# First attention block: the angle computation moved to a direct arcsine form, with weight splitting and elementwise work redistributed over Pool, ScalarE and VectorE

A Trainium2 kernel in raw Bass, reviewed for correctness before it was run.

## The reference

~~~python
import numpy as np
import jax
import jax.numpy as jnp
def _softmax(x, axis=-1):
    return jax.nn.softmax(x, axis=axis)
def _gelu(x):
    return jax.nn.gelu(x, approximate=True)
def _silu(x):
    return jax.nn.silu(x)
def _sigmoid(x):
    return jax.nn.sigmoid(x)
def _layernorm(x, axis=-1, eps=1e-05):
    m = jnp.mean(x, axis=axis, keepdims=True)
    v = jnp.var(x, axis=axis, keepdims=True)
    return (x - m) / jnp.sqrt(v + eps)
def _scatter_add(tgt, idx, src, axis=0):
    return tgt.at[idx].add(src)
def _segment_sum(src, seg, n):
    return jax.ops.segment_sum(src, seg, n)
kernel_name = 'mk_hybrid_d1_jaxref_r8_591ad9'
def setup_inputs(seed: int=0):
    np.random.seed(seed)
    _w = jnp.asarray
    def _L0_attn_a_setup():
        import jax, jax.numpy as jnp
        import numpy as np
        H = 128
        I = 512
        TAU = 9
        LN_EPS = 1e-12
        def _l2_normalize(x):
            n = jnp.sqrt(jnp.sum(x * x, axis=-1, keepdims=True))
            return x / jnp.maximum(n, 1e-12)
        key = jax.random.key(seed)
        k1, k2, k3, k4 = jax.random.split(key, 4)
        return {'hidden_states': jax.random.normal(k1, (4, 256, H), jnp.float32), 'ln_weight': jnp.ones((H,), jnp.float32), 'ln_bias': jnp.zeros((H,), jnp.float32), 'k_weight': 0.02 * jax.random.normal(k2, (I, H), jnp.float32), 'q_weight': 0.02 * jax.random.normal(k3, (I, H), jnp.float32), 'bias': 0.001 * jax.random.normal(k4, (H,), jnp.float32)}
    _L0_attn_a_in = _L0_attn_a_setup()
    def _L0_attn_b_setup():
        import jax, jax.numpy as jnp
        import numpy as np
        B, S, D, H = (4, 1024, 128, 16)
        HD = D // H
        def elu_feature_map(x):
            return jax.nn.elu(x) + 1.0
        key = jax.random.key(seed)
        k1, k2, k3 = jax.random.split(key, 3)
        x = jax.random.normal(k1, (B, S, D), dtype=jnp.float32)
        w_qkv = jax.random.normal(k2, (3 * D, D), dtype=jnp.float32) * D ** (-0.5)
        w_out = jax.random.normal(k3, (D, D), dtype=jnp.float32) * D ** (-0.5)
        return {'x': x, 'w_qkv': w_qkv, 'w_out': w_out}
    _L0_attn_b_in = _L0_attn_b_setup()
    def _L0_ffn_setup():
        import jax, jax.numpy as jnp
        import numpy as np
        B, S, DIM = (4, 256, 128)
        E, K, HID = (8, 2, 512)
        key = jax.random.key(seed)
        ks = jax.random.split(key, 8)
        init = lambda k, sh: jax.random.normal(k, sh, jnp.float32) * 0.02
        return {'x': jax.random.normal(ks[0], (B, S, DIM), jnp.float32), 'gate_w': init(ks[1], (DIM, E)), 'gate_b': jnp.zeros((E,), jnp.float32), 'w1': init(ks[2], (E, DIM, HID)), 'b1': jnp.zeros((E, HID), jnp.float32), 'w2': init(ks[3], (E, HID, DIM)), 'b2': jnp.zeros((E, DIM), jnp.float32), 'ws1': init(ks[4], (DIM, HID)), 'bs1': jnp.zeros((HID,), jnp.float32), 'ws2': init(ks[5], (HID, DIM)), 'bs2': jnp.zeros((DIM,), jnp.float32)}
    _L0_ffn_in = _L0_ffn_setup()
    _d = {'L0_attn_a_hidden_states': _L0_attn_a_in['hidden_states'], 'L0_attn_a_ln_weight': _L0_attn_a_in['ln_weight'], 'L0_attn_a_ln_bias': _L0_attn_a_in['ln_bias'], 'L0_attn_a_k_weight': _L0_attn_a_in['k_weight'], 'L0_attn_a_q_weight': _L0_attn_a_in['q_weight'], 'L0_attn_a_bias': _L0_attn_a_in['bias'], 'L0_attn_b_w_qkv': _L0_attn_b_in['w_qkv'], 'L0_attn_b_w_out': _L0_attn_b_in['w_out'], 'L0_ffn_gate_w': _L0_ffn_in['gate_w'], 'L0_ffn_gate_b': _L0_ffn_in['gate_b'], 'L0_ffn_w1': _L0_ffn_in['w1'], 'L0_ffn_b1': _L0_ffn_in['b1'], 'L0_ffn_w2': _L0_ffn_in['w2'], 'L0_ffn_b2': _L0_ffn_in['b2'], 'L0_ffn_ws1': _L0_ffn_in['ws1'], 'L0_ffn_bs1': _L0_ffn_in['bs1'], 'L0_ffn_ws2': _L0_ffn_in['ws2'], 'L0_ffn_bs2': _L0_ffn_in['bs2']}
    _x0 = _d['L0_attn_a_hidden_states']
    _d['L0_attn_a_hidden_states'] = jax.random.normal(jax.random.fold_in(jax.random.key(seed), 1), (8, 512, 128), dtype=_x0.dtype)
    del _x0
    return _d
def reference(L0_attn_a_hidden_states, L0_attn_a_ln_weight, L0_attn_a_ln_bias, L0_attn_a_k_weight, L0_attn_a_q_weight, L0_attn_a_bias, L0_attn_b_w_qkv, L0_attn_b_w_out, L0_ffn_gate_w, L0_ffn_gate_b, L0_ffn_w1, L0_ffn_b1, L0_ffn_w2, L0_ffn_b2, L0_ffn_ws1, L0_ffn_bs1, L0_ffn_ws2, L0_ffn_bs2):
    def _L0_attn_a_ref(hidden_states, ln_weight, ln_bias, k_weight, q_weight, bias):
        import jax, jax.numpy as jnp
        import numpy as np
        H = 128
        I = 512
        TAU = 9
        LN_EPS = 1e-12
        def _l2_normalize(x):
            n = jnp.sqrt(jnp.sum(x * x, axis=-1, keepdims=True))
            return x / jnp.maximum(n, 1e-12)
        lead_shape = hidden_states.shape[:-1]
        x = hidden_states.reshape(-1, H)
        mu = jnp.mean(x, axis=-1, keepdims=True)
        var = jnp.mean(jnp.square(x - mu), axis=-1, keepdims=True)
        x = (x - mu) * jax.lax.rsqrt(var + LN_EPS) * ln_weight + ln_bias
        Q = _l2_normalize(x)
        K = _l2_normalize(k_weight)
        s = jnp.clip(jnp.einsum('nh,ih->ni', Q, K), -1.0 + 1e-06, 1.0 - 1e-06)
        B = jnp.power(1.0 - jnp.arccos(s) / jnp.pi, TAU)
        X = jnp.einsum('ni,ih->nh', B, q_weight)
        X = _l2_normalize(X) + bias
        return X.reshape(*lead_shape, H)
    def _L0_attn_b_ref(x, w_qkv, w_out):
        import jax, jax.numpy as jnp
        import numpy as np
        B, S, D, H = (4, 1024, 128, 16)
        HD = D // H
        def elu_feature_map(x):
            return jax.nn.elu(x) + 1.0
        Bv, Sv, Dv = x.shape
        qkv = (x @ w_qkv.T).reshape(Bv, Sv, 3, H, HD)
        qkv = jnp.transpose(qkv, (2, 0, 3, 1, 4))
        q, k, v = (qkv[0], qkv[1], qkv[2])
        q = elu_feature_map(q)
        k = elu_feature_map(k)
        kv = jnp.einsum('bhsd,bhse->bhde', k, v)
        out = jnp.einsum('bhsd,bhde->bhse', q, kv)
        k_sum = k.sum(axis=2)
        normalizer = jnp.einsum('bhsd,bhd->bhs', q, k_sum)[..., None]
        normalizer = jnp.maximum(normalizer, 1e-06)
        out = (out / normalizer).transpose(0, 2, 1, 3).reshape(Bv, Sv, Dv)
        return out @ w_out.T
    def _L0_ffn_ref(x, gate_w, gate_b, w1, b1, w2, b2, ws1, bs1, ws2, bs2):
        import jax, jax.numpy as jnp
        import numpy as np
        B, S, DIM = (4, 256, 128)
        E, K, HID = (8, 2, 512)
        orig_shape = x.shape
        xf = x.reshape(-1, DIM)
        logits = xf @ gate_w + gate_b
        top_w, top_i = jax.lax.top_k(logits, K)
        gw = jax.nn.softmax(top_w, axis=-1).astype(xf.dtype)
        combine = (gw[:, :, None] * jax.nn.one_hot(top_i, E, dtype=xf.dtype)).sum(axis=1)
        out = jnp.zeros_like(xf)
        for e in range(E):
            h = jax.nn.gelu(xf @ w1[e] + b1[e], approximate=False)
            out = out + combine[:, e:e + 1] * (h @ w2[e] + b2[e])
        shared = jax.nn.gelu(xf @ ws1 + bs1, approximate=False) @ ws2 + bs2
        return (out + shared).reshape(orig_shape)
    x = L0_attn_a_hidden_states
    x = x + _L0_attn_a_ref(_layernorm(x, axis=-1), L0_attn_a_ln_weight, L0_attn_a_ln_bias, L0_attn_a_k_weight, L0_attn_a_q_weight, L0_attn_a_bias)
    x = x + _L0_ffn_ref(_layernorm(x, axis=-1), L0_ffn_gate_w, L0_ffn_gate_b, L0_ffn_w1, L0_ffn_b1, L0_ffn_w2, L0_ffn_b2, L0_ffn_ws1, L0_ffn_bs1, L0_ffn_ws2, L0_ffn_bs2)
    x = x + _L0_attn_b_ref(_layernorm(x, axis=-1), L0_attn_b_w_qkv, L0_attn_b_w_out)
    x = x + _L0_ffn_ref(_layernorm(x, axis=-1), L0_ffn_gate_w, L0_ffn_gate_b, L0_ffn_w1, L0_ffn_b1, L0_ffn_w2, L0_ffn_b2, L0_ffn_ws1, L0_ffn_bs1, L0_ffn_ws2, L0_ffn_bs2)
    return x
_drawn_inputs = setup_inputs
def setup_inputs(seed=0):
    import zlib
    import numpy as np
    out = dict(_drawn_inputs(seed))
    spreads = {'L0_attn_a_ln_weight': (1.0, 0.6),
     'L0_attn_a_ln_bias': (0.0, 0.749),
     'L0_ffn_gate_b': (0.0, 0.1),
     'L0_ffn_b1': (0.0, 0.1),
     'L0_ffn_b2': (0.0, 0.1),
     'L0_ffn_bs1': (0.0, 0.1),
     'L0_ffn_bs2': (0.0, 0.1)}
    factors = {'L0_attn_a_bias': 28.67}
    for name, (base, spread) in spreads.items():
        noise = np.random.default_rng([zlib.crc32(name.encode()), seed]).standard_normal(out[name].shape)
        drawn = base * np.exp(spread * noise) if base else spread * noise
        out[name] = jnp.asarray(drawn.astype(out[name].dtype))
    for name, factor in factors.items():
        out[name] = (out[name] * factor).astype(out[name].dtype)
    return out
~~~

## The kernel before

This version passed the check below.

Parts that the change does not touch are left out, as marked.

~~~python
from contextlib import ExitStack
import numpy as np
import concourse.bass as bass
from concourse import mybir
ALU = mybir.AluOpType
ACT = mybir.ActivationFunctionType
F32 = mybir.dt.float32
F16 = mybir.dt.float16
BF16 = mybir.dt.bfloat16
U32 = mybir.dt.uint32
I32 = mybir.dt.int32
AX = mybir.AxisListType
RMAX = bass.bass_isa.ReduceOp.max
P = 128
LN_EPS = 1e-5
HEADS, HEAD_DIM = 16, 8
E = 8
TPG = 4
GT = TPG * P
HB = 4
X_SCALE = 1024.0
ROW = 2 * P + 4
AT_DEST, AT_GATE = 2 * P, 2 * P + 2
QUARTER_PI = float(np.pi / 4)
RS_TILES = 2
RU = RS_TILES * P
def wait(engine, semaphore, value):
    if isinstance(value, int) and value <= 0:
        return
    engine.wait_ge(semaphore, value)
def settle(engine, passed):
    engine.sem_inc(passed, 1)
def steps(engine, count, unroll, parts, table=None):
    most = max(lag for lag, _ in parts)
    first = unroll * (1 + -(-max(0, most - 1) // unroll)) if unroll > 2 else 2 * -(-(most + 1) // 2)
# ... lines 36 to 57 left out
def build(nc, x_in, ln_w, ln_b, k_w, q_w, a_bias, w_qkv, w_out, gate_w, gate_b,
          w1, b1, w2, b2, ws1, bs1, ws2, bs2, out):
    B, S, D = x_in.shape
    NG = B * S // GT
    NT = NG * TPG
    TOK = NT * P
    assert D == P and S == GT
    REGION = TOK + RU
    UNITS = (2 * TOK + E * (RU - 1)) // RU
    UNITS = -(-UNITS // 4) * 4
    SPARE = UNITS - 2 * TOK // RU
    HT = NT // 2
    PADS = E + SPARE
    NA = 2 * NG
    WE = (E + 1) * HB * P
    routed = nc.dram_tensor("routed_rows", [E * REGION + SPARE * RU, ROW // 2], I32).ap()
    results = nc.dram_tensor("expert_results", [2 * TOK + PADS * RU, D], F32).ap()
    ctx = ExitStack()
    with ctx:
        def sb(name, shape, dt=F32):
            return ctx.enter_context(nc.sbuf_tensor(name, shape, dt))
        def sem(name):
            return ctx.enter_context(nc.semaphore(name))
        X = sb("X", [P, NT, D])
# ... lines 82 to 92 left out
        QT = sb("QT", [P, TOK])
        XT = QT[:].bitcast(F16).rearrange("p (g c t) -> p g c t", g=NG, c=2)
        W1H, W1L = sb("W1H", [P, WE], F16), sb("W1L", [P, WE], F16)
        W2H, W2L = sb("W2H", [P, WE], F16), sb("W2L", [P, WE], F16)
        KW, KT, QW = sb("KW", [P, HB, D]), sb("KT", [P, HB * P]), sb("QW", [P, HB, D])
        WQKV, WQKVT = sb("WQKV", [P, 3, D]), sb("WQKVT", [P, 3 * D])
        WO, WOT = sb("WO", [P, D]), sb("WOT", [P, D])
        GWT, GB = sb("GWT", [P, E]), sb("GB", [P, E])
        GS = sb("GS", [P, 2, E], F16)
        B1R, B1T = sb("B1R", [(E + 1) * HB, P]), sb("B1T", [P, (E + 1) * HB])
        B2A = sb("B2A", [E + 1, D])
        LNW, LNB = sb("LNW", [P, 1]), sb("LNB", [P, 1])
        ABIAS = sb("ABIAS", [P, D])
# ... lines 106 to 108 left out
        mask = sb("mask", [P, D + HEADS])
        iota_e, region_of = sb("iota_e", [P, 1, E]), sb("region_of", [P, E])
        chain_on = sb("chain_on", [P, E, NT // 2])
        unit_no = sb("unit_no", [P, UNITS])
        iota_i = sb("iota_i", [P, UNITS], I32)
        dest = sb("dest", [P, NT, 2], I32)
        halfneg, quarter, tiny = sb("halfneg", [P, 1]), sb("quarter", [P, 1]), sb("tiny", [P, 1])
        amax, amaxr = sb("amax", [P, 4]), sb("amaxr", [P, 4])
        scl = sb("scl", [P, 12])
        S1, S2, SG, SH = (scl[:, i:i + 1] for i in range(4))
        INV1, INV2, INVG, SB = (scl[:, i:i + 1] for i in range(4, 8))
        peaks = sb("peaks", [P, 2, NG])
        kss, krs = sb("kss", [P, HB]), sb("krs", [P, HB])
        BN = sb("BN", [P, NT, 6])
        MEAN, VAR = sb("MEAN", [P, NT]), sb("VAR", [P, NT])
        RS, VA, VB, EST = (sb(n, [P, NT]) for n in ("RS", "VA", "VB", "EST"))
        PB = sb("PB", [P, 2, HB, GT])
        quarters = PB[:].rearrange("p r b t -> p (r b t)")
        XN = quarters[:, 0:2 * GT].rearrange("p (r t d) -> p r t d", r=2, t=TPG)
        XTF = quarters[:, 2 * GT:4 * GT].rearrange("p (r t) -> p r t", r=2)
        YSQ = quarters[:, 4 * GT:6 * GT].rearrange("p (r t) -> p r t", r=2)
        RN = quarters[:, 6 * GT:8 * GT].rearrange("p (r t) -> p r t", r=2)
        SC, RR = sb("SC", [P, 4, 1024]), sb("RR", [P, 4, 1024])
        SS, RX = sb("SS", [P, 2, TPG]), sb("RX", [P, 2, TPG])
        junk = sb("junk", [P, TPG, D])
        XR = quarters.bitcast(F16).rearrange("p (t n) -> p t n", t=NT)
        XHL = carve([2 * TPG * ROW]).bitcast(F16).rearrange("p (r t c n) -> p r t c n", r=2, t=TPG, c=2)
        HF = SC
# ... lines 137 to 139 left out
        XNG = carve([2, TPG, D])
        carved[0] = parts_at
        HH = carve([2 * HB * GT // 2]).bitcast(F16).rearrange("p (r b t) -> p r b t", r=2, b=HB)
        HL = carve([2 * HB * GT // 2]).bitcast(F16).rearrange("p (r b t) -> p r b t", r=2, b=HB)
        HHF, HLF = HH.rearrange("p r b t -> p r (b t)"), HL.rearrange("p r b t -> p r (b t)")
        CBS, CT = carve([2, TPG, E + 1]), carve([2, TPG, P])[0:E + 1]
        SLQ = sb("SLQ", [P, 2, TPG, 2], U32)
        GW = sb("GW", [P, NT, 2])
        CB = sb("CB", [P, NT, E + 1])
        DD, TH = sb("DD", [P, NT]), sb("TH", [P, NT])
        IXF, SLF = sb("IXF", [P, NT, 2]), sb("SLF", [P, NT, 2])
        PM = sb("PM", [P, NT, E], BF16)
        D1 = sb("D1", [P, E, HT])
        CN, CNI, NTI = sb("CN", [P, E]), sb("CNI", [P, E], I32), sb("NTI", [P, E], I32)
        PADF, PADI = sb("PADF", [P, E]), sb("PADI", [P, E], I32)
        NTF, CUM, JUMP = sb("NTF", [P, E]), sb("CUM", [P, E]), sb("JUMP", [P, E])
        UE, UR, UM = sb("UE", [P, UNITS]), sb("UR", [P, UNITS]), sb("UM", [P, UNITS])
        URI = sb("URI", [P, UNITS], I32)
        UW, UB = sb("UW", [P, UNITS], I32), sb("UB", [P, UNITS], I32)
        routing_at = carved[0]
        LG, MX = carve([NT, E]), carve([NT, 8])
        IX = carve([NT, 8]).bitcast(U32)
        OH, CB2, EX, PLACE = carve([2, HT, E]), carve([2, HT, E]), carve([E, HT]), carve([HT, E])
        SLT = CB2
        assert carved[0] <= NA * 1024, carved[0]
        carved[0] = routing_at
        XG = carve([4 * ROW]).bitcast(F16).rearrange("p (u r n) -> p u r n", u=4, r=RS_TILES)
        XT2 = carve([2 * RU]).bitcast(F16).rearrange("p (u c t) -> p u c t", u=2, c=2)
        YT = carve([4, RS_TILES, D])
        DST = sb("DST", [P, 4, RS_TILES], U32)
        GI = sb("GI", [P, 4, RS_TILES])
        YG = RR
        assert carved[0] <= NA * 1024, carved[0]
        carved[0] = parts_at
        QF, KF = carve([2, GT]), carve([2, TPG, D])
        QP, KP = carve([2, GT]), carve([2, TPG, D])
        QM, KM = YSQ, RN
        VF = carve([2, TPG, D + 1])
        KVM = carve([2, D + HEADS])
        NRM, RNR = carve([2, TPG, HEADS]), carve([2, TPG, HEADS])
        OB2 = carve([2, TPG, D])
        OT = carve([2, GT])
        assert carved[0] <= NA * 1024, carved[0]
        PA = [ctx.enter_context(nc.psum_tensor(f"PA{i}", [P, 1024], F32)) for i in range(2)]
        PBk = [ctx.enter_context(nc.psum_tensor(f"PB{i}", [P, 512], F32)) for i in range(2)]
        PC = [ctx.enter_context(nc.psum_tensor(f"PC{i}", [P, 512], F32)) for i in range(2)]
# ... lines 186 to 190 left out
        USES = [("setup", (0, 0), (1, 1), (1, 0)),
# ... lines 192 to 202 left out
        def of_half(half, *parts):
            g0 = NG // 2 * half
            return [(lag, lambda g, h, k, part=part: part(g0 + g, h, k, "ab"[half])) for lag, part in parts]
        def used(ring, part, slot):
            n = 0
            for name, *rings in USES:
# ... lines 209 to 211 left out
            raise ValueError(part)
        def read(ring, part, slot, n):
            return used(ring, part, slot) + n + 1
        names = """x_loaded kw_loaded small_loaded w1_loaded w2_loaded consts_made
            scales_made peak_made amax_made amax_reduced gate_split bias_scaled w_hi w_split
            k_squares k_prepared k_rs k_normed setup_t wot_copied pool_passed act_passed dve_passed
            bn_done stat_step var_ready root_ready xn_done
            yt_a ysq_a norm_a qt_a bias_added
            s_ready u_ready r_ready c_ready w_ready v_ready z_ready
            at_ready sq_ready p3_ready s6_ready p9_ready o_ready ss_ready rx_ready
            xh_ready xl_ready xt_ready gate_ready route_step pm_ready counts_ready places_ready
            gap_ready th_ready routed_out_ready rows_ready
            cbs_ready cbt_ready scattered0 scattered1 h1_ready hh_ready hl_ready y_ready
            table_step table_ready pads_made pads_stored
            xg_loaded0 xg_loaded1 xg_loaded2 xg_loaded3 tr_ready rh_ready rhh_ready
# ... lines 227 to 231 left out
        ROUTE_STEPS = 2 * HT + 14
        CONSTS, SCALE_STEPS, TABLE_STEPS = 23, 10, 35
        def roots(norm):
            return norm + 2
        xg_loaded = [s[f"xg_loaded{i}"] for i in range(4)]
        yg_loaded = [s[f"yg_loaded{i}"] for i in range(4)]
        scattered = [s[f"scattered{i}"] for i in range(2)]
        result_stored = [s[f"result_stored{i}"] for i in range(4)]
        x_view = x_in.rearrange("b (t p) d -> p (b t) d", p=P)
        out_view = out.rearrange("b (t p) d -> p (b t) d", p=P)
        results_view = results[0:2 * TOK, :].rearrange("(t p k) d -> p t (k d)", p=P, k=2)
        def table_values(engine_type, table, stride):
            def values(u, n):
                _, found = nc.values_load_multi_w_load_instructions(
                    table[0:1, bass.ds(u, n)], [engine_type], min_val=0, max_val=(E - 1) * stride,
# ... lines 247 to 251 left out
        def _(sp):
# ... lines 253 to 265 left out
            sp.dma_start(w1_stage[:, 0:E * HB * P].rearrange("p (e n) -> p e n", e=E),
                         w1.rearrange("e d n -> d e n")).then_inc(s["w1_loaded"], 16)
            sp.dma_start(w1_stage[:, E * HB * P:WE], ws1).then_inc(s["w1_loaded"], 16)
            sp.dma_start(w2_stage[:, 0:E * HB * P].rearrange("p (e h d) -> p e h d", e=E, h=HB),
                         w2.rearrange("e (h p) d -> p e h d", p=P)).then_inc(s["w2_loaded"], 16)
            sp.dma_start(w2_stage[:, E * HB * P:WE].rearrange("p (h d) -> p h d", h=HB),
                         ws2.rearrange("(h p) d -> p h d", p=P)).then_inc(s["w2_loaded"], 16)
            for layer in range(2):
                sp.wait_ge(s["table_ready"], layer + 1)
# ... lines 275 to 310 left out
        def _(pool):
            made = [0]
            def const(ins):
                made[0] += 1
                ins.then_inc(s["consts_made"], 1)
                pool.wait_ge(s["consts_made"], made[0])
            const(pool.memset(halfneg[:], -0.5))
            const(pool.memset(quarter[:], QUARTER_PI))
            const(pool.memset(tiny[:], 1e-30))
            const(pool.memset(ident[:], 0.0))
            const(pool.affine_select(out=ident[:], in_=ident[:], compare_op=ALU.not_equal, fill=1.0,
                                     base=0, pattern=[[-1, P]], channel_multiplier=1))
            const(pool.tensor_copy(identh[:], ident[:]))
            const(pool.memset(onesf[:], 1.0))
# ... lines 325 to 347 left out
            pool.wait_ge(s["k_squares"], HB)
            pool.tensor_scalar(kss[:], kss[:], 1e-24, None, ALU.max).then_inc(s["k_prepared"], 1)
            pool.wait_ge(s["k_prepared"], 1)
            power(krs[:], kss[:], HB).then_inc(s["k_rs"], 1)
            pool.wait_ge(s["amax_made"], 3)
            pool.partition_all_reduce(amaxr[:], amax[:], P, RMAX).then_inc(s["amax_reduced"], 1)
            def add_bias(g, h, k):
                pool.wait_ge(s["xn_done"], TPG * (g + 1))
                pool.tensor_tensor(out=X[:, bass.ds(g * TPG, TPG), :], in0=X[:, bass.ds(g * TPG, TPG), :],
                                   in1=ABIAS[:].unsqueeze(1).to_broadcast([P, TPG, D]),
                                   op=ALU.add).then_inc(s["bias_added"], 1)
            pool.wait_ge(s["small_loaded"], 16 * 12)
            steps(pool, NG, 2, [(0, add_bias)])
            def square(n, h, k):
                pool.wait_ge(a_read[k % 2], read("A", "score", k % 2, 2 * h + k // 2))
                pool.tensor_tensor(out=big[:, bass.ds(n * 1024, 1024)], in0=SC[:, k, :], in1=SC[:, k, :],
                                   op=ALU.mult).then_inc(s["u_ready"], 1)
            pool.wait_ge(s["w_split"], 4)
            steps(pool, NA, 4, [(0, square)])
            def sixth(n, h, k):
                pool.wait_ge(s["p3_ready"], n + 1)
                pool.tensor_tensor(out=SC[:, k, :], in0=RR[:, k, :], in1=RR[:, k, :],
                                   op=ALU.mult).then_inc(s["s6_ready"], 1)
            def x_scale(n, h, k):
                if k % 2 == 0:
                    return
                g, slot = 2 * h + k // 2, k // 2
                pool.wait_ge(s["ss_ready"], TPG * (g + 1))
                wait(pool, c_read[slot], used("C", "value", slot) + h)
                settle(pool, s["pool_passed"])
                pool.tensor_scalar(RX[:, slot, :], SS[:, slot, :], float((1e-12 * (np.pi / 2) ** 9) ** 2), None,
                                   ALU.max).then_inc(s["rx_ready"], 1)
                pool.wait_ge(s["rx_ready"], g * 2 + 1)
                power(RX[:, slot, :], RX[:, slot, :], TPG).then_inc(s["rx_ready"], 1)
            steps(pool, NA, 4, [(1, sixth), (4, x_scale)])
            pool.wait_ge(s["at_ready"], NA)
            pool.memset(pad_rows[:], 0.0).then_inc(s["pads_made"], 1)
            pool.wait_ge(s["pads_made"], 1)
            pool.iota(pad_rows[:, :, :, AT_DEST:AT_GATE].bitcast(I32),
                      pattern=[[RU, PADS], [P, RS_TILES], [0, 1]], base=2 * TOK,
                      channel_multiplier=1).then_inc(s["pads_made"], 1)
            for layer in range(2):
# ... lines 390 to 392 left out
                def scatter(n, h, k):
# ... lines 394 to 398 left out
                    for t in range(TPG):
                        for c in range(2):
                            pool.indirect_dma_start(
                                routed, bass.IndirectOffsetOnAxis(ap=SLQ[:, slot, t, c:c + 1], axis=0),
                                XHL[:, slot, t, c, :].bitcast(I32), None).then_inc(scattered[slot], 16)
                steps(pool, NA, 4, [(0, scatter)])
                def store_results(u, h, k):
                    n = layer * UNITS + u
                    pool.wait_ge(c_read[k % 2], read("C", f"routed{layer}", k % 2, 2 * h + k // 2))
                    pool.wait_ge(s["dst_ready"], n + 1)
                    settle(pool, s["pool_passed"])
                    for r in range(RS_TILES):
                        pool.indirect_dma_start(
                            results, bass.IndirectOffsetOnAxis(ap=DST[:, k, r:r + 1], axis=0),
                            YT[:, k, r, :], None).then_inc(result_stored[k], 16)
                steps(pool, UNITS, 4, [(0, store_results)])
        @block.scalar
        def _(act):
            def root(n):
                act.wait_ge(s["var_ready"], n)
                act.activation(EST[:], VA[:], ACT.Abs_reciprocal_sqrt).then_inc(s["root_ready"], 1)
            act.wait_ge(s["kw_loaded"], 16)
            for b in range(HB):
                act.activation(junk[:, b, :], KW[:, b, :], ACT.Square,
                               accum_out=kss[:, b:b + 1]).then_inc(s["k_squares"], 1)
            def query_affine(g, h, k):
# ... lines 425 to 427 left out
                act.activation(YSQ[:, k, :], PBk[k][:], ACT.Square, scale=LNW[:],
                               bias=LNB[:]).then_inc(s["ysq_a"], 1)
                act.activation(QT[:, bass.ds(g * GT, GT)], PBk[k][:], ACT.Identity, scale=LNW[:],
                               bias=LNB[:]).then_inc(b_read[k], 1)
            def query_norm(g, h, k):
                act.wait_ge(s["norm_a"], g + 1)
                wait(act, s["qt_a"], g - 1)
                act.activation(RN[:, k, :], PC[k][:], ACT.Abs_reciprocal_sqrt,
                               bias=tiny[:]).then_inc(c_read[k], 1)
            act.wait_ge(s["consts_made"], CONSTS)
            root(1)
            root(2)
            steps(act, NG, 2, [(1, query_norm), (0, query_affine)])
            act.wait_ge(s["scales_made"], SCALE_STEPS)
            act.wait_ge(s["w1_loaded"], 32)
            act.wait_ge(s["w2_loaded"], 32)
            for hi, stage, scale_ in ((W1H, w1_stage, S1), (W2H, w2_stage, S2)):
                for c in range(2):
                    part_ = slice(c * WE // 2, (c + 1) * WE // 2)
                    act.activation(hi[:, part_], stage[:, part_], ACT.Copy, scale=scale_).then_inc(s["w_hi"], 1)
            def inverse_cosine(n, h, k):
                act.wait_ge(s["u_ready"], n + 1)
                u = big[:, bass.ds(n * 1024, 1024)]
                wait(act, s["z_ready"], n - 3)
                settle(act, s["act_passed"])
                act.activation(RR[:, k, :], u, ACT.Abs_reciprocal_sqrt, scale=-1.0,
                               bias=1.0).then_inc(s["r_ready"], 1)
            def half_angle(n, h, k):
                act.wait_ge(s["c_ready"], n + 1)
                act.activation(RR[:, k, :], RR[:, k, :], ACT.Square, scale=-1.0,
                               bias=1.0).then_inc(s["w_ready"], 1)
                act.wait_ge(s["w_ready"], n + 1)
                act.activation(RR[:, k, :], RR[:, k, :],
                               ACT.Abs_reciprocal_sqrt).then_inc(s["v_ready"], 1)
            steps(act, NA, 4, [(3, half_angle), (1, inverse_cosine)])
            def angle(n, h, k):
                act.wait_ge(s["z_ready"], n + 1)
                z = big[:, bass.ds(n * 1024, 1024)]
                wait(act, s["p9_ready"], n - 3)
                settle(act, s["act_passed"])
                act.activation(RR[:, k, :], z, ACT.Arctan).then_inc(s["at_ready"], 1)
                act.wait_ge(s["at_ready"], n + 1)
                act.activation(SC[:, k, :], RR[:, k, :], ACT.Square,
                               bias=quarter[:]).then_inc(s["sq_ready"], 1)
            def value_squares(n, h, k):
                if k % 2 == 0:
                    return
                g, slot = 2 * h + k // 2, k // 2
                act.wait_ge(s["o_ready"], g + 1)
                wait(act, s["rx_ready"], 2 * (g - 1))
                wait(act, s["ss_ready"], TPG * g)
                for t in range(TPG):
                    act.activation(junk[:, t, :], PC[slot][:, t * D:(t + 1) * D], ACT.Square,
                                   accum_out=SS[:, slot, t:t + 1]).then_inc(s["ss_ready"], 1)
            act.wait_ge(s["z_ready"], NA)
            act.wait_ge(s["k_squares"], HB)
            steps(act, NA, 4, [(0, angle), (4, value_squares)])
            for layer in range(2):
                if layer:
                    root(roots(2))
                    def lin_exp(g, h, k):
                        act.wait_ge(s["l_kv_ready"], g + 1)
                        wait(act, s["l_kf"], g - 1)
# ... lines 491 to 494 left out
                        wait(act, s["l_state"], g - 1)
                        act.activation(VF[:, k, :, 0:D], kv[:, :, D:2 * D], ACT.Copy).then_inc(a_read[k], 1)
                        act.wait_ge(s["l_q_ready"], g + 1)
                        wait(act, s["l_qf"], g - 1)
                        act.activation(QM[:, k, :], PC[k][:], ACT.Exp).then_inc(s["l_qe"], 1)
                        act.activation(QP[:, k, :], PC[k][:], ACT.Relu).then_inc(c_read[k], 1)
                    def lin_turn_out(g, h, k):
                        act.wait_ge(s["l_ot"], g + 1)
                        wait(act, s["l_fin"], g - 1)
                        act.activation(OT[:, k, :], PA[k][:, 0:GT], ACT.Copy).then_inc(a_read[k], 1)
                    def lin_turn_x(g, h, k):
                        act.wait_ge(s["l_xt"], g + 1)
                        wait(act, s["l_q_ready"], g - 1)
                        act.activation(XTF[:, k, :], PBk[k][:], ACT.Copy).then_inc(b_read[k], 1)
                    steps(act, NG, 2, [(1, lin_exp), (0, lin_turn_x), (2, lin_turn_out)])
                def hi_part(g, h, k, half):
# ... lines 511 to 513 left out
                    act.activation(XR[:, bass.ds(g * TPG, TPG), 0:D], XNG[:, k, :, :], ACT.Copy,
                                   scale=X_SCALE).then_inc(s["xh_ready"], 1)
                def turn(g, h, k, half):
                    n = layer * NG + g
                    act.wait_ge(s["xt_ready"], n + 1)
                    act.activation(XT[:, bass.ds(g, 1), :, :].rearrange("p a c t -> p (a c t)"),
                                   PBk[k][:].bitcast(F16), ACT.Copy).then_inc(b_read[k], 1)
                root(roots(1 + 2 * layer))
                wait(act, s["h1_ready"], layer * NA)
                wait(act, s["xl_ready"], layer * NG)
                wait(act, s["rows_ready"], layer * 4 * NG)
                if layer == 0:
                    act.wait_ge(s["s_ready"], NA)
                    act.wait_ge(s["o_ready"], NG)
                for half in range(2):
                    steps(act, NG // 2, 2, of_half(half, (0, hi_part), (1, turn)))
                    act.wait_ge(s["gap_ready"], 2 * layer + half + 1)
                    tiles = slice(half * HT, (half + 1) * HT)
                    act.activation(TH[:, tiles], DD[:, tiles], ACT.Tanh, scale=0.5).then_inc(s["th_ready"], 1)
                def gates_slot(n, h, k):
                    if k % 2:
# ... lines 535 to 537 left out
                    act.activation(CBS[:, slot, :, :], CB[:, bass.ds(g * TPG, TPG), :],
                                   ACT.Copy).then_inc(s["cbs_ready"], 1)
                def turn_gates(n, h, k):
                    if k % 2:
# ... lines 542 to 545 left out
                    act.activation(CT[:, slot, :, :].rearrange("p t c -> p (t c)"),
                                   PBk[slot][0:E + 1, :], ACT.Copy).then_inc(b_read[slot], 1)
                def shared_gelu(n, h, k):
                    m = layer * NA + n
                    act.wait_ge(s["h1_ready"], m + 1)
                    wait(act, s["hl_ready"], m - 3)
                    for b in range(2):
                        col = E * HB + 2 * (k % 2) + b
                        ins = act.activation(HF[:, k, b * GT:(b + 1) * GT], PA[k % 2][:, b * GT:(b + 1) * GT],
                                             ACT.Gelu, scale=INV1, bias=B1T[:, col:col + 1])
                    ins.then_inc(a_read[k % 2], 1)
                wait(act, s["hl_ready"], layer * NA)
                wait(act, s["rhl_ready"], layer * UNITS)
                act.wait_ge(s["routed_out_ready"], 2 * (layer + 1))
                steps(act, NA, 4, [(0, gates_slot), (0, shared_gelu), (1, turn_gates)])
                def routed_gelu(u, h, k, b1_at):
# ... lines 562 to 565 left out
                    for b in range(HB):
                        ins = act.activation(HF[:, k, b * RU:(b + 1) * RU], PA[k % 2][:, b * RU:(b + 1) * RU],
                                             ACT.Gelu, scale=INV1, bias=B1T[:, bass.ds(b1_at + b, 1)])
                    ins.then_inc(a_read[k % 2], 1)
                def routed_out(u, h, k, _):
                    m = layer * UNITS + u
# ... lines 572 to 584 left out
        def _(pe):
# ... lines 586 to 630 left out
            for layer in range(2):
# ... lines 632 to 711 left out
                def shared_up(n, h, k):
                    g, m = 2 * h + k // 2, layer * NA + n
                    wait(pe, a_read[k % 2], used("A", sp_, k % 2) + 2 * h + k // 2)
                    for b in range(2):
                        c = (E * HB + 2 * (k % 2) + b) * P
# ... lines 717 to 731 left out
                def shared_down(n, h, k):
# ... lines 733 to 736 left out
                    wait(pe, c_read[slot], used("C", sp_, slot) + h)
                    pe.wait_ge(b_read[slot], read("B", sp_, slot, h))
                    for t in range(TPG):
                        o = PC[slot][:, t * D:(t + 1) * D]
                        for b in range(HB):
                            c = (E * HB + b) * P
                            hh, hl = HH[:, slot, b, t * P:(t + 1) * P], HL[:, slot, b, t * P:(t + 1) * P]
                            pe.matmul(o, hh, W2H[:, c:c + P], start=(b == 0), stop=False)
                            pe.matmul(o, hh, W2L[:, c:c + P], start=False, stop=False)
                            pe.matmul(o, hl, W2H[:, c:c + P], start=False, stop=False)
                        last = pe.matmul(o, CT[:, slot, t, :], B2A[:], start=False, stop=True)
                    last.then_inc(s["y_ready"], 1)
                pe.wait_ge(s["w_split"], 4)
                pe.wait_ge(s["bias_scaled"], 1)
                steps(pe, NA, 4, [(0, shared_up), (1, gate_turn), (2, shared_down)])
                rp = f"routed{layer}"
                def routed_turn(u, h, k, _):
                    pe.wait_ge(xg_loaded[k], 16 * (layer * (UNITS // 4) + h + 1))
                    if isinstance(u, int) and u < 2:
# ... lines 756 to 762 left out
                def routed_up(u, h, k, w_at):
                    pe.wait_ge(b_read[k % 2], read("B", rp, k % 2, 2 * h + k // 2))
                    wait(pe, a_read[k % 2], used("A", rp, k % 2) + 2 * h + k // 2)
                    xh, xl = XT2[:, k % 2, 0, :], XT2[:, k % 2, 1, :]
                    for b in range(HB):
# ... lines 768 to 792 left out
        def _(dve):
# ... lines 794 to 862 left out
            def largest_weights(g, h, k):
                n = WE // NG
                for i, stage in ((0, w1_stage), (1, w2_stage)):
                    dve.tensor_reduce(peaks[:, i, bass.ds(g, 1)], stage[:, bass.ds(g * n, n)], AX.X, ALU.max,
                                      apply_absolute_value=True).then_inc(s["peak_made"], 1)
            dve.wait_ge(s["w1_loaded"], 32)
            dve.wait_ge(s["w2_loaded"], 32)
            steps(dve, NG, 2, [(0, normalise_a), (2, query), (0, largest_weights)])
            dve.wait_ge(s["peak_made"], 2 * NG)
            dve.tensor_reduce(amax[:, 0:2], peaks[:], AX.X, ALU.max).then_inc(s["amax_made"], 1)
            dve.tensor_reduce(amax[:, 2:3], GWT[:], AX.X, ALU.max,
                              apply_absolute_value=True).then_inc(s["amax_made"], 1)
# ... lines 875 to 878 left out
            made = [0]
            def scale(ins):
                made[0] += 1
                ins.then_inc(s["scales_made"], 1)
                dve.wait_ge(s["scales_made"], made[0])
            largest, bound = scl[:, 8:11], scl[:, 11:12]
            scale(dve.tensor_scalar(largest, amaxr[:, 0:3], 1e-12, None, ALU.max))
# ... lines 886 to 894 left out
            assert made[0] == SCALE_STEPS
            dve.tensor_scalar(B2A[:], B2A[:], SB[0:E + 1], None, ALU.mult).then_inc(s["bias_scaled"], 1)
            dve.tensor_scalar(GS[:, 0, :], GWT[:], SG, None, ALU.mult).then_inc(s["gate_split"], 1)
            dve.wait_ge(s["gate_split"], 1)
            dve.scalar_tensor_tensor(GS[:, 1, :], GWT[:], SG, GS[:, 0, :], ALU.mult,
                                     ALU.subtract).then_inc(s["gate_split"], 1)
            n = 0
            for lo, hi, stage, scale_ in ((W1L, W1H, w1_stage, S1), (W2L, W2H, w2_stage, S2)):
                for c in range(2):
                    part_, n = slice(c * WE // 2, (c + 1) * WE // 2), n + 1
                    dve.wait_ge(s["w_hi"], n)
                    dve.scalar_tensor_tensor(lo[:, part_], stage[:, part_], scale_, hi[:, part_], ALU.mult,
                                             ALU.subtract).then_inc(s["w_split"], 1)
            def clip(n, h, k):
                dve.wait_ge(s["s_ready"], n + 1)
                wait(dve, s["z_ready"], n - 3)
                dve.tensor_scalar(SC[:, k, :], PA[k % 2][:], 1.0 - 1e-6, -1.0 + 1e-6, ALU.min,
                                  ALU.max).then_inc(a_read[k % 2], 1)
            def cosine(n, h, k):
                dve.wait_ge(s["r_ready"], n + 1)
                dve.scalar_tensor_tensor(RR[:, k, :], big[:, bass.ds(n * 1024, 1024)], 1.0, RR[:, k, :], ALU.subtract,
                                         ALU.mult).then_inc(s["c_ready"], 1)
            def tangent(n, h, k):
                dve.wait_ge(s["v_ready"], n + 1)
                dve.tensor_tensor(big[:, bass.ds(n * 1024, 1024)], SC[:, k, :], RR[:, k, :],
                                  ALU.mult).then_inc(s["z_ready"], 1)
            steps(dve, NA, 4, [(4, tangent), (2, cosine), (0, clip)])
            def third(n, h, k):
                dve.wait_ge(s["sq_ready"], n + 1)
                dve.scalar_tensor_tensor(RR[:, k, :], RR[:, k, :], QUARTER_PI, SC[:, k, :], ALU.add,
                                         ALU.mult).then_inc(s["p3_ready"], 1)
            def ninth(n, h, k):
                g, slot = 2 * h + k // 2, k // 2
                dve.wait_ge(s["s6_ready"], n + 1)
                wait(dve, s["o_ready"], g - 1)
                dve.tensor_tensor(PB[:, slot, 2 * (k % 2):2 * (k % 2) + 2, :].rearrange("p b t -> p (b t)"),
                                  RR[:, k, :], SC[:, k, :], ALU.mult).then_inc(s["p9_ready"], 1)
            def add_values(n, h, k):
                if k % 2 == 0:
                    return
# ... lines 935 to 939 left out
                    last = dve.scalar_tensor_tensor(row, PC[slot][:, t * D:(t + 1) * D],
                                                    RX[:, slot, t:t + 1], row, ALU.mult, ALU.add)
                last.then_inc(c_read[slot], 1)
                dve.wait_ge(c_read[slot], read("C", "value", slot, h))
                settle(dve, s["dve_passed"])
                bn(1, g)
            steps(dve, NA, 4, [(3, ninth), (0, third), (5, add_values)])
            statistics(1)
            for layer in range(2):
                sp_, rp = f"shared{layer}", f"routed{layer}"
                if layer:
                    part = "linear"
                    def lin_bn(g, h, k):
                        dve.wait_ge(c_read[k], read("C", "linear", k, 2 * h + 1))
                        settle(dve, s["dve_passed"])
                        bn(3, g)
# ... lines 956 to 959 left out
                    def lin_elu(g, h, k):
                        dve.wait_ge(s["l_ke"], 2 * (g + 1))
                        wait(dve, s["l_state"], g - 1)
                        dve.scalar_tensor_tensor(KF[:, k, :, :].rearrange("p t d -> p (t d)"), KM[:, k, :],
                                                 1.0, KP[:, k, :, :].rearrange("p t d -> p (t d)"), ALU.min,
                                                 ALU.add).then_inc(s["l_kf"], 1)
                        dve.wait_ge(c_read[k], read("C", "linear", k, 2 * h))
                        wait(dve, s["l_out"], g - 1)
                        dve.scalar_tensor_tensor(QF[:, k, :], QM[:, k, :], 1.0, QP[:, k, :], ALU.min,
                                                 ALU.add).then_inc(s["l_qf"], 1)
                    def lin_mask(g, h, k):
                        dve.wait_ge(s["l_state"], g + 1)
# ... lines 972 to 974 left out
                        dve.tensor_scalar(KVM[:, k, D:D + HEADS], mask[:, D:D + HEADS],
                                          PBk[k][:, D:D + 1], None, ALU.mult).then_inc(b_read[k], 1)
                    def lin_divide(g, h, k):
                        dve.wait_ge(s["l_out"], g + 1)
                        o = PA[k][:].rearrange("p (t c) -> p t c", t=TPG)
                        dve.tensor_scalar(NRM[:, k, :, :], o[:, :, D:D + HEADS], 1e-6, None,
                                          ALU.max).then_inc(s["l_nrm"], 1)
                        dve.wait_ge(s["l_nrm"], g + 1)
                        dve.reciprocal(RNR[:, k, :, :], NRM[:, k, :, :]).then_inc(s["l_rnr"], 1)
                        dve.wait_ge(s["l_rnr"], g + 1)
                        wait(dve, s["l_ot"], g - 1)
                        dve.tensor_tensor(OB2[:, k, :, :].rearrange("p t (n e) -> p t n e", n=HEADS),
                                          o[:, :, 0:D].rearrange("p t (n e) -> p t n e", n=HEADS),
                                          RNR[:, k, :, :].unsqueeze(3).to_broadcast([P, TPG, HEADS, HEAD_DIM]),
                                          ALU.mult).then_inc(a_read[k], 1)
                    def lin_add(g, h, k):
                        dve.wait_ge(s["l_fin"], g + 1)
                        dve.tensor_tensor(X[:, xg(g), :], PC[k][:].rearrange("p (t d) -> p t d", t=TPG),
                                          X[:, xg(g), :], ALU.add).then_inc(c_read[k], 1)
                    steps(dve, NG, 2, [(2, lin_mask), (3, lin_add), (0, lin_normalise),
                                       (2, lin_divide), (3, lin_bn), (1, lin_elu)])
# ... lines 996 to 1182 left out
_INS = ["L0_attn_a_hidden_states", "L0_attn_a_ln_weight", "L0_attn_a_ln_bias", "L0_attn_a_k_weight",
# ... lines 1184 to 1186 left out
def kernel(**inputs):
# ... lines 1188 to 1191 left out
    for name in _INS:
        a = np.ascontiguousarray(inputs[name])
        arrays[f"in_{name}"] = a
        args.append(nc.dram_tensor(f"in_{name}", a.shape, mybir.dt.from_np(a.dtype),
                                   kind="ExternalInput").ap())
    shape = inputs[_INS[0]].shape
    out = nc.dram_tensor("out_x", shape, F32, kind="ExternalOutput").ap()
# ... lines 1199 to 1202 left out
~~~

## The change

The change replaces the half-angle route to arccos with arctan(s/√(1−s²)) + π/2. This removes several elementwise passes per score tile and folds the clip into a `min` against `ROOT_MAX`. The fp16 high parts of the expert weights move from ScalarE to Pool in eight chunks, and VectorE interleaves the low parts with the tangents. The tangents first fill the part of `big` that the staged weights do not use. ScalarE takes over the squaring passes in statically unrolled loops, so Pool keeps only the bias add and the row scaling.

~~~diff
--- before.py
+++ after.py
@@ -20,9 +20,13 @@
 HB = 4
 X_SCALE = 1024.0
 ROW = 2 * P + 4
 AT_DEST, AT_GATE = 2 * P, 2 * P + 2
-QUARTER_PI = float(np.pi / 4)
+HALF_PI = float(np.pi / 2)
+CLIP = float(np.float32(1.0 - 1e-6))
+ROOT_MAX = float(1.0 / np.sqrt(1.0 - CLIP * CLIP))
+GUARD = float((1e-12 * np.pi ** 9) ** 2)
+CHUNKS = 8
 RS_TILES = 2
 RU = RS_TILES * P
 def wait(engine, semaphore, value):
     if isinstance(value, int) and value <= 0:
@@ -111,9 +115,9 @@
         chain_on = sb("chain_on", [P, E, NT // 2])
         unit_no = sb("unit_no", [P, UNITS])
         iota_i = sb("iota_i", [P, UNITS], I32)
         dest = sb("dest", [P, NT, 2], I32)
-        halfneg, quarter, tiny = sb("halfneg", [P, 1]), sb("quarter", [P, 1]), sb("tiny", [P, 1])
+        halfneg, halfpi, tiny = sb("halfneg", [P, 1]), sb("halfpi", [P, 1]), sb("tiny", [P, 1])
         amax, amaxr = sb("amax", [P, 4]), sb("amaxr", [P, 4])
         scl = sb("scl", [P, 12])
         S1, S2, SG, SH = (scl[:, i:i + 1] for i in range(4))
         INV1, INV2, INVG, SB = (scl[:, i:i + 1] for i in range(4, 8))
@@ -216,9 +220,9 @@
             scales_made peak_made amax_made amax_reduced gate_split bias_scaled w_hi w_split
             k_squares k_prepared k_rs k_normed setup_t wot_copied pool_passed act_passed dve_passed
             bn_done stat_step var_ready root_ready xn_done
             yt_a ysq_a norm_a qt_a bias_added
-            s_ready u_ready r_ready c_ready w_ready v_ready z_ready
+            s_ready u_ready r_ready
             at_ready sq_ready p3_ready s6_ready p9_ready o_ready ss_ready rx_ready
             xh_ready xl_ready xt_ready gate_ready route_step pm_ready counts_ready places_ready
             gap_ready th_ready routed_out_ready rows_ready
             cbs_ready cbt_ready scattered0 scattered1 h1_ready hh_ready hl_ready y_ready
@@ -236,8 +240,15 @@
         xg_loaded = [s[f"xg_loaded{i}"] for i in range(4)]
         yg_loaded = [s[f"yg_loaded{i}"] for i in range(4)]
         scattered = [s[f"scattered{i}"] for i in range(2)]
         result_stored = [s[f"result_stored{i}"] for i in range(4)]
+        def angles_done(engine, n, h, k):
+            engine.wait_ge(a_read[k % 2], read("A", "score", k % 2, 2 * h + k // 2))
+        def z_slot(n):
+            at = (n + NA - CHUNKS + 1) % NA
+            return big[:, at * 1024:(at + 1) * 1024]
+        def weight_part(c):
+            return slice(c % (CHUNKS // 2) * 2 * WE // CHUNKS, (c % (CHUNKS // 2) + 1) * 2 * WE // CHUNKS)
         x_view = x_in.rearrange("b (t p) d -> p (b t) d", p=P)
         out_view = out.rearrange("b (t p) d -> p (b t) d", p=P)
         results_view = results[0:2 * TOK, :].rearrange("(t p k) d -> p t (k d)", p=P, k=2)
         def table_values(engine_type, table, stride):
@@ -314,9 +325,9 @@
                 made[0] += 1
                 ins.then_inc(s["consts_made"], 1)
                 pool.wait_ge(s["consts_made"], made[0])
             const(pool.memset(halfneg[:], -0.5))
-            const(pool.memset(quarter[:], QUARTER_PI))
+            const(pool.memset(halfpi[:], HALF_PI))
             const(pool.memset(tiny[:], 1e-30))
             const(pool.memset(ident[:], 0.0))
             const(pool.affine_select(out=ident[:], in_=ident[:], compare_op=ALU.not_equal, fill=1.0,
                                      base=0, pattern=[[-1, P]], channel_multiplier=1))
@@ -355,32 +366,27 @@
                 pool.wait_ge(s["xn_done"], TPG * (g + 1))
                 pool.tensor_tensor(out=X[:, bass.ds(g * TPG, TPG), :], in0=X[:, bass.ds(g * TPG, TPG), :],
                                    in1=ABIAS[:].unsqueeze(1).to_broadcast([P, TPG, D]),
                                    op=ALU.add).then_inc(s["bias_added"], 1)
+            pool.wait_ge(s["scales_made"], SCALE_STEPS)
+            for c in range(CHUNKS):
+                hi, stage, scale_ = ((W1H, w1_stage, S1), (W2H, w2_stage, S2))[c // (CHUNKS // 2)]
+                part_ = weight_part(c)
+                pool.tensor_scalar(hi[:, part_], stage[:, part_], scale_, None, ALU.mult).then_inc(s["w_hi"], 1)
             pool.wait_ge(s["small_loaded"], 16 * 12)
             steps(pool, NG, 2, [(0, add_bias)])
-            def square(n, h, k):
-                pool.wait_ge(a_read[k % 2], read("A", "score", k % 2, 2 * h + k // 2))
-                pool.tensor_tensor(out=big[:, bass.ds(n * 1024, 1024)], in0=SC[:, k, :], in1=SC[:, k, :],
-                                   op=ALU.mult).then_inc(s["u_ready"], 1)
-            pool.wait_ge(s["w_split"], 4)
-            steps(pool, NA, 4, [(0, square)])
-            def sixth(n, h, k):
-                pool.wait_ge(s["p3_ready"], n + 1)
-                pool.tensor_tensor(out=SC[:, k, :], in0=RR[:, k, :], in1=RR[:, k, :],
-                                   op=ALU.mult).then_inc(s["s6_ready"], 1)
             def x_scale(n, h, k):
                 if k % 2 == 0:
                     return
                 g, slot = 2 * h + k // 2, k // 2
                 pool.wait_ge(s["ss_ready"], TPG * (g + 1))
                 wait(pool, c_read[slot], used("C", "value", slot) + h)
                 settle(pool, s["pool_passed"])
-                pool.tensor_scalar(RX[:, slot, :], SS[:, slot, :], float((1e-12 * (np.pi / 2) ** 9) ** 2), None,
+                pool.tensor_scalar(RX[:, slot, :], SS[:, slot, :], GUARD, None,
                                    ALU.max).then_inc(s["rx_ready"], 1)
                 pool.wait_ge(s["rx_ready"], g * 2 + 1)
                 power(RX[:, slot, :], RX[:, slot, :], TPG).then_inc(s["rx_ready"], 1)
-            steps(pool, NA, 4, [(1, sixth), (4, x_scale)])
+            steps(pool, NA, 4, [(0, x_scale)])
             pool.wait_ge(s["at_ready"], NA)
             pool.memset(pad_rows[:], 0.0).then_inc(s["pads_made"], 1)
             pool.wait_ge(s["pads_made"], 1)
             pool.iota(pad_rows[:, :, :, AT_DEST:AT_GATE].bitcast(I32),
@@ -437,39 +443,31 @@
             act.wait_ge(s["consts_made"], CONSTS)
             root(1)
             root(2)
             steps(act, NG, 2, [(1, query_norm), (0, query_affine)])
-            act.wait_ge(s["scales_made"], SCALE_STEPS)
-            act.wait_ge(s["w1_loaded"], 32)
-            act.wait_ge(s["w2_loaded"], 32)
-            for hi, stage, scale_ in ((W1H, w1_stage, S1), (W2H, w2_stage, S2)):
-                for c in range(2):
-                    part_ = slice(c * WE // 2, (c + 1) * WE // 2)
-                    act.activation(hi[:, part_], stage[:, part_], ACT.Copy, scale=scale_).then_inc(s["w_hi"], 1)
-            def inverse_cosine(n, h, k):
+            def score_square(n, h, k):
+                act.wait_ge(s["s_ready"], n + 1)
+                if n >= 4:
+                    angles_done(act, n - 4, h - 1, k)
+                act.activation(SC[:, k, :], PA[k % 2][:], ACT.Square).then_inc(s["u_ready"], 1)
+            def score_root(n, h, k):
                 act.wait_ge(s["u_ready"], n + 1)
-                u = big[:, bass.ds(n * 1024, 1024)]
-                wait(act, s["z_ready"], n - 3)
-                settle(act, s["act_passed"])
-                act.activation(RR[:, k, :], u, ACT.Abs_reciprocal_sqrt, scale=-1.0,
+                act.activation(SC[:, k, :], SC[:, k, :], ACT.Abs_reciprocal_sqrt, scale=-1.0,
                                bias=1.0).then_inc(s["r_ready"], 1)
-            def half_angle(n, h, k):
-                act.wait_ge(s["c_ready"], n + 1)
-                act.activation(RR[:, k, :], RR[:, k, :], ACT.Square, scale=-1.0,
-                               bias=1.0).then_inc(s["w_ready"], 1)
-                act.wait_ge(s["w_ready"], n + 1)
-                act.activation(RR[:, k, :], RR[:, k, :],
-                               ACT.Abs_reciprocal_sqrt).then_inc(s["v_ready"], 1)
-            steps(act, NA, 4, [(3, half_angle), (1, inverse_cosine)])
+            for n in range(NA + 1):
+                if n < NA:
+                    score_square(n, n // 4, n % 4)
+                if n:
+                    score_root(n - 1, (n - 1) // 4, (n - 1) % 4)
             def angle(n, h, k):
-                act.wait_ge(s["z_ready"], n + 1)
-                z = big[:, bass.ds(n * 1024, 1024)]
                 wait(act, s["p9_ready"], n - 3)
-                settle(act, s["act_passed"])
-                act.activation(RR[:, k, :], z, ACT.Arctan).then_inc(s["at_ready"], 1)
+                act.activation(RR[:, k, :], z_slot(n), ACT.Arctan).then_inc(s["at_ready"], 1)
+            def angle_square(n, h, k):
                 act.wait_ge(s["at_ready"], n + 1)
-                act.activation(SC[:, k, :], RR[:, k, :], ACT.Square,
-                               bias=quarter[:]).then_inc(s["sq_ready"], 1)
+                act.activation(SC[:, k, :], RR[:, k, :], ACT.Square, bias=halfpi[:]).then_inc(s["sq_ready"], 1)
+            def sixth(n, h, k):
+                act.wait_ge(s["p3_ready"], n + 1)
+                act.activation(SC[:, k, :], RR[:, k, :], ACT.Square).then_inc(s["s6_ready"], 1)
             def value_squares(n, h, k):
                 if k % 2 == 0:
                     return
                 g, slot = 2 * h + k // 2, k // 2
@@ -478,11 +476,16 @@
                 wait(act, s["ss_ready"], TPG * g)
                 for t in range(TPG):
                     act.activation(junk[:, t, :], PC[slot][:, t * D:(t + 1) * D], ACT.Square,
                                    accum_out=SS[:, slot, t:t + 1]).then_inc(s["ss_ready"], 1)
-            act.wait_ge(s["z_ready"], NA)
             act.wait_ge(s["k_squares"], HB)
-            steps(act, NA, 4, [(0, angle), (4, value_squares)])
+            for n in (NA - 2, NA - 1):
+                angles_done(act, n, n // 4, n % 4)
+            for n in range(NA + 5):
+                for lag, part in ((0, angle), (2, sixth), (0, angle_square), (5, value_squares)):
+                    u = n - lag
+                    if 0 <= u < NA:
+                        part(u, u // 4, u % 4)
             for layer in range(2):
                 if layer:
                     root(roots(2))
                     def lin_exp(g, h, k):
@@ -522,9 +525,8 @@
                 wait(act, s["h1_ready"], layer * NA)
                 wait(act, s["xl_ready"], layer * NG)
                 wait(act, s["rows_ready"], layer * 4 * NG)
                 if layer == 0:
-                    act.wait_ge(s["s_ready"], NA)
                     act.wait_ge(s["o_ready"], NG)
                 for half in range(2):
                     steps(act, NG // 2, 2, of_half(half, (0, hi_part), (1, turn)))
                     act.wait_ge(s["gap_ready"], 2 * layer + half + 1)
@@ -745,9 +747,9 @@
                             pe.matmul(o, hh, W2L[:, c:c + P], start=False, stop=False)
                             pe.matmul(o, hl, W2H[:, c:c + P], start=False, stop=False)
                         last = pe.matmul(o, CT[:, slot, t, :], B2A[:], start=False, stop=True)
                     last.then_inc(s["y_ready"], 1)
-                pe.wait_ge(s["w_split"], 4)
+                pe.wait_ge(s["w_split"], CHUNKS)
                 pe.wait_ge(s["bias_scaled"], 1)
                 steps(pe, NA, 4, [(0, shared_up), (1, gate_turn), (2, shared_down)])
                 rp = f"routed{layer}"
                 def routed_turn(u, h, k, _):
@@ -897,32 +899,29 @@
             dve.tensor_scalar(GS[:, 0, :], GWT[:], SG, None, ALU.mult).then_inc(s["gate_split"], 1)
             dve.wait_ge(s["gate_split"], 1)
             dve.scalar_tensor_tensor(GS[:, 1, :], GWT[:], SG, GS[:, 0, :], ALU.mult,
                                      ALU.subtract).then_inc(s["gate_split"], 1)
-            n = 0
-            for lo, hi, stage, scale_ in ((W1L, W1H, w1_stage, S1), (W2L, W2H, w2_stage, S2)):
-                for c in range(2):
-                    part_, n = slice(c * WE // 2, (c + 1) * WE // 2), n + 1
-                    dve.wait_ge(s["w_hi"], n)
-                    dve.scalar_tensor_tensor(lo[:, part_], stage[:, part_], scale_, hi[:, part_], ALU.mult,
-                                             ALU.subtract).then_inc(s["w_split"], 1)
-            def clip(n, h, k):
-                dve.wait_ge(s["s_ready"], n + 1)
-                wait(dve, s["z_ready"], n - 3)
-                dve.tensor_scalar(SC[:, k, :], PA[k % 2][:], 1.0 - 1e-6, -1.0 + 1e-6, ALU.min,
-                                  ALU.max).then_inc(a_read[k % 2], 1)
-            def cosine(n, h, k):
+            def weight_rest(c):
+                lo, hi, stage, scale_ = ((W1L, W1H, w1_stage, S1), (W2L, W2H, w2_stage, S2))[c // (CHUNKS // 2)]
+                part_ = weight_part(c)
+                dve.wait_ge(s["w_hi"], c + 1)
+                dve.scalar_tensor_tensor(lo[:, part_], stage[:, part_], scale_, hi[:, part_], ALU.mult,
+                                         ALU.subtract).then_inc(s["w_split"], 1)
+            def tangent(n, h, k):
                 dve.wait_ge(s["r_ready"], n + 1)
-                dve.scalar_tensor_tensor(RR[:, k, :], big[:, bass.ds(n * 1024, 1024)], 1.0, RR[:, k, :], ALU.subtract,
-                                         ALU.mult).then_inc(s["c_ready"], 1)
-            def tangent(n, h, k):
-                dve.wait_ge(s["v_ready"], n + 1)
-                dve.tensor_tensor(big[:, bass.ds(n * 1024, 1024)], SC[:, k, :], RR[:, k, :],
-                                  ALU.mult).then_inc(s["z_ready"], 1)
-            steps(dve, NA, 4, [(4, tangent), (2, cosine), (0, clip)])
+                if n >= CHUNKS - 1:
+                    dve.wait_ge(s["w_split"], CHUNKS)
+                dve.scalar_tensor_tensor(z_slot(n), SC[:, k, :], ROOT_MAX, PA[k % 2][:], ALU.min,
+                                         ALU.mult).then_inc(a_read[k % 2], 1)
+            for n in range(NA):
+                tangent(n, n // 4, n % 4)
+                if n < CHUNKS - 1:
+                    weight_rest(n)
+                    if n == CHUNKS - 2:
+                        weight_rest(n + 1)
             def third(n, h, k):
                 dve.wait_ge(s["sq_ready"], n + 1)
-                dve.scalar_tensor_tensor(RR[:, k, :], RR[:, k, :], QUARTER_PI, SC[:, k, :], ALU.add,
+                dve.scalar_tensor_tensor(RR[:, k, :], RR[:, k, :], HALF_PI, SC[:, k, :], ALU.add,
                                          ALU.mult).then_inc(s["p3_ready"], 1)
             def ninth(n, h, k):
                 g, slot = 2 * h + k // 2, k // 2
                 dve.wait_ge(s["s6_ready"], n + 1)
@@ -942,9 +941,9 @@
                 last.then_inc(c_read[slot], 1)
                 dve.wait_ge(c_read[slot], read("C", "value", slot, h))
                 settle(dve, s["dve_passed"])
                 bn(1, g)
-            steps(dve, NA, 4, [(3, ninth), (0, third), (5, add_values)])
+            steps(dve, NA, 4, [(3, ninth), (0, third), (7, add_values)])
             statistics(1)
             for layer in range(2):
                 sp_, rp = f"shared{layer}", f"routed{layer}"
                 if layer:
~~~

## The check

The check is the build for the chip, then a run in the instruction-level simulator with its race detector on. The run must end, and the outputs must be finite and agree with the reference within bounds. The ways it can end:

A. it passes
B. a data race: two accesses to the same memory (SBUF, PSUM or DRAM) that nothing orders, a PSUM bank conflict among them
C. a semaphore race: a wait that different increments can meet, or an increment or clear that is not ordered with a wait and can change what the wait sees
D. deadlock or hang: instructions wait on each other for ever, whether the build finds the cycle, the simulator stops, or the run times out
E. NaN or inf turns up in an output or on the way
F. wrong values: finite, but they differ from the reference by more than the check allows
G. a read of memory that was never written or still holds another tile's data, or an access out of bounds
H. the build refuses the kernel: no space, an operand or instruction that the hardware rules do not allow, or a check of the builder such as low-precision accumulation
I. the chip stops the program with an error

## The review, before the run

Sizes: NG = 8, NA = 16, WE = 4608, CHUNKS = 8.

**Staged weights against z in `big`.** `z_slot` maps n to (n + 9) % 16. Trips 0–6 use slots 9–15 and trips 7–15 use slots 0–8. Two stages take 2·4608 = 9216 = 9·1024 columns, exactly slots 0–8 if they are carved from column 0. Trip 7 onward waits `dve.wait_ge(s["w_split"], CHUNKS)`. All eight `weight_rest` calls are issued by n = 6, and `weight_rest(7)` waits for `w_hi` 8, so Pool's stage reads are covered as well. The stage offsets, and that slots 9–15 are idle, are not visible. This place deserves the least trust.

**Chunk counts.** `weight_part` gives four slices of 1152 per matrix. `w_hi` and `w_split` each reach 8, and PE now waits for `CHUNKS`. Pool does not wait on `w1_loaded` itself. It waits for `scales_made`, which VectorE raises only after waiting for both loads.

**PA.** ScalarE's Square and VectorE's tangent both read `PA[k % 2]`. They are ordered by `u_ready`, then `r_ready`, then the tangent's `a_read` increment, which also releases PE. There is one increment per trip, eight per slot, as before. Neighbouring trips use different PA tensors, so ScalarE and VectorE do not meet in a bank.

**First-phase deadlock.** ScalarE issues sq(0), sq(1), root(0), sq(2), root(1). sq(2) needs PE score(2), which needs tangent(0), which needs root(0), already issued. The pattern repeats for every trip.

**SC and RR reuse.** `score_square(n)` waits for tangent(n−4) through `angles_done`. Before the angle loop ScalarE waits for the last tangent of both slots, which covers every z and every SC read. `angle(n)` waits `p9_ready` ≥ n−3, so `ninth(n-4)` has finished with RR and SC. `angle_square` and `sixth` have own-engine waits or the chain through `p3_ready`.

**Second-phase deadlock.** ScalarE trip n runs angle(n), sixth(n−2), angle_square(n), value_squares(n−5). VectorE trip n runs ninth(n−3), third(n), add_values(n−7).
- angle(n) needs ninth(n−4), in VectorE trip n−1. That needs sixth(n−4) from ScalarE trip n−2 and third(n−2), both fed earlier.
- value_squares for group g runs in ScalarE trip 2g+6. It needs PE value(g), so add_values(g−2) in VectorE trip 2g+4. third(2g+4) there needs angle_square from ScalarE trip 2g+4.
- `rx_ready` ≥ 2(g−1) needs x_scale(g−2), hence add_values(g−4) in VectorE trip 2g.
- Lag 7 gives `steps` a `first` of 12 out of 16, leaving four trips. A remainder of one group of `unroll` trips already occurs with `NG // 2` = 4 and unroll 2.

**Pool order.** `scales_made` needs only earlier Pool results. Moving `add_bias` behind the weight work blocks no earlier consumer: add_values needs `rx_ready`, which Pool raises later still.

**Removed waits.** ScalarE's `s_ready` NA is now implied by `score_square(15)`. `pad_rows` still waits `at_ready` NA, after every z read. The dropped `settle` calls sat in dynamic trips that are now static. The deleted semaphores and `quarter` appear in no visible remaining use.

**Numerics.** π − arccos s = π/2 + arctan(s/√(1−s²)). The cube, sixth and ninth powers follow. The common factor is now π⁹, and `GUARD` = (1e-12·π⁹)² matches it before normalisation. `ROOT_MAX` is about 700 and replaces the clip. With 128-dimensional unit vectors s has a deviation near 0.09, so over two million scores |s| stays near 0.5 and z near 0.6. Neither the pole nor a large arctan argument is reached. The fp16 split remains hi plus remainder.

**Operand rules.** The tangent has one PSUM input. Pool touches only SBUF. The bias constant `halfpi` is covered by the `CONSTS` wait.

Chances: A 83%, B 5%, C 2%, D 3%, E 1%, F 2%, G 1%, H 2%, I 1%.

Forecast: A.

## The result

The version passed the check. It also gave the right result on a Trainium2 chip.

## Why

No run with a part left out is shown, so the evidence is one passing check, one correct chip result, and the order that the code imposes. Sizes: NG = 8, NA = 16, WE = 4608, CHUNKS = 8. Every slip named below is not run.

**Weights staged in `big`.** `at = (n + NA - CHUNKS + 1) % NA` sends trips 0 to 6 to slots 9 to 15 and trips 7 to 15 to slots 0 to 8. If the two stages fill `big` from column 0, they hold 2·4608 = 9216 columns, exactly slots 0 to 8. The first seven tangents therefore miss them. From trip 7, `dve.wait_ge(s["w_split"], CHUNKS)` holds the write until all eight chunks are split. All eight `weight_rest` calls come earlier in VectorE's order, and each waits for Pool's `w_hi`, so Pool's reads are finished too. Without the `+ 1`, trip 0 would write columns 8192 to 9215. The last chunk of the second matrix occupies 8064 to 9215 and would not yet be split.

**Score loop.** ScalarE issues the square of trip n and then the root of trip n−1. The square of trip 2 needs a score tile that appears to need PA slot 0 back from tangent(0), which needs `r_ready` 1. That root is already issued ahead of the square. With a lag of two, the square of trip 2 would stand before the root of trip 0 in ScalarE's code, and the two would wait on each other through PE and VectorE. VectorE also has `weight_rest` between tangents. It waits on Pool, and the wait that stands before Pool's chunk loop is for `scales_made`, which VectorE raises before its first tangent.

**PSUM.** ScalarE's Square and VectorE's tangent read the same `PA[k % 2]`. The PSUM page of the Trainium skill says that two engines in one bank and quadrant at the same time collide even when both only read. The chain `u_ready`, `r_ready`, tangent keeps them apart, and the next square uses the other PA tensor. The tangent's `.then_inc(a_read[k % 2], 1)` gives the tile back after its last read.

**SC and RR.** `angles_done(act, n - 4, h - 1, k)` waits for the tangent that last read the SC slot. The waits for trips NA−2 and NA−1 cover the last tangent on each PA slot, hence every z. `wait(act, s["p9_ready"], n - 3)` makes `ninth(n-4)` the last reader before RR and SC are written again.

**Angle loop.** In ScalarE's code, angle(n) stands before sixth(n−2), and angle_square(n) comes after both. angle(n) needs ninth(n−4), which needs sixth(n−4), issued two trips earlier. With a lag of four for `sixth`, sixth(n−4) would stand behind angle(n) and the loop would stop. With a lag of zero, sixth(n) would stand ahead of angle_square(n), which it needs through `third(n)`.

**Numbers.** π − arccos s equals π/2 + arctan(s/√(1−s²)). `HALF_PI` is used in both the square and the cube, so each ninth power carries the common factor π⁹. Normalisation removes it, and `GUARD` follows it. `ROOT_MAX` bounds the root where the old code clipped the score. VectorE takes the low part as the remainder against Pool's stored fp16 value, so Pool's rounding of the high part need not match ScalarE's.

**Not settled.** The stage offsets, `steps`, and PE's score and value parts are in left-out lines. Scores near ±1 are unlikely with these inputs, so the `ROOT_MAX` bound was probably not exercised.

## On a chip

Arctan and Abs_reciprocal_sqrt are table-driven on the chip; the ScalarE page of the Trainium skill says that each table is an approximation with its own error budget. The correct Trainium2 result shows that they follow closely enough for the inputs used. Neither run is shown to cover scores near ±1, where the root is large.

## The review in hindsight

The forecast was right. The deciding step was the count of `z_slot`: "Trips 0–6 use slots 9–15 and trips 7–15 use slots 0–8", set against 9216 staged columns and the `w_split` wait at trip 7. The review said openly that the stage offsets were not visible, and it gave that place the least trust.

The trace of the angle loop also held. It placed the waits it listed in numbered trips of the other engine and found that the needed part had been issued earlier.

One gap is real but harmless. The first-phase deadlock trace says "The pattern repeats for every trip" without counting `weight_rest`, which sits between tangents and waits for Pool's `w_hi`. That link makes the score loop depend on Pool. The review's separate paragraph on Pool order closes it, since the wait before Pool's chunk loop is for `scales_made`, but the two paragraphs were never joined.

## What to carry to other kernels

When a loop starts writing into a buffer that still holds staged input, count which trip first touches the staged columns and check that a wait on every reader stands before that trip. When elementwise passes move to another engine, write out each engine's issue order by trip and check that every wait is met by something issued earlier. When two engines read one PSUM tile, look for the semaphore chain between the two reads, because the chip treats reads by two engines of one bank and quadrant at the same time as a collision.
